# A change to a kernel

A Trainium2 kernel in raw Bass. Each change is traced through the code before it is run; then its result is given, and at the end why.

## The inputs

From the reference program:

~~~python
kernel_name = 'mk_xattn_ffn_d1_seqx_r4_2ed512'
~~~

The reference program's inputs, by name, type and shape:

~~~text
x: float32 [128, 128, 256]
ctx_1024: float32 [128, 128, 256]
L0_xattn_Wq: float32 [256, 256]
L0_xattn_Wk: float32 [256, 256]
L0_xattn_Wv: float32 [256, 256]
L0_xattn_Wo: float32 [256, 256]
L0_ffn_shared_up: float32 [2, 128, 256]
L0_ffn_shared_down: float32 [2, 256, 128]
L0_ffn_routed_up: float32 [16, 128, 256]
L0_ffn_routed_down: float32 [16, 256, 128]
L0_ffn_router_w: float32 [16, 256]
~~~

## The kernel

This version passes the check below. Parts that the changes do not touch are left out, as marked.

~~~python
import concourse.bass as bass
from concourse import mybir
from contextlib import ExitStack
F32 = mybir.dt.float32
F32R = mybir.dt.float32r
BF16 = mybir.dt.bfloat16
I32 = mybir.dt.int32
ALU = mybir.AluOpType
ACT = mybir.ActivationFunctionType
AX = mybir.AxisListType
P = 128
B, S, E = 128, 128, 256
KC = E // P
NH, HD = 16, 16
GT = 4
G = B // GT
T = GT * P
NSH, NRT, TOPK, EH = 2, 16, 4, 128
NX = NSH + NRT
HW = 2 * HD
SCALE = 1.0 / HD ** 0.5
EPS = 1e-5
RT = 512
NT = (B * S * TOPK + NRT * (RT - 1)) // RT
SETS = -(-NT // 4)
SET = 4 * RT
NU = NT + G
W = E + 2 * NRT
AHEAD = 6
ATT_BANKS = {"S": [0, 1, 2, 3], "K0": [4], "K1": [6], "Q0": [4], "Q1": [6], "VA": [4], "VB": [6], "PV": [5], "OTR": [7],
             "MT": [5], "OT": [7], "XT": [1, 2], "XT2": [1, 2], "RL": [1], "RK": [1], "OP": [0], "ST": [4, 5, 6, 7]}
FFN_BANKS = {"TR": lambda u: [0, 1], "U": lambda r: [2 + r % 2], "DN": lambda u: [4 + 2 * (u % 2), 5 + 2 * (u % 2)]}
def attention_steps():
    out = [("LN1", 0), ("NA1", 0), ("XT", 0), ("K0", 0), ("K1", 0), ("Q0", 0), ("Q1", 0), ("VA", 0), ("VB", 0), ("VA", 1), ("VB", 1),
           ("LN1", 1), ("NA1", 1), ("XT", 1), ("S", 0), ("MT", 0), ("ST", 0)]
    for n in range(B):
        g, i = divmod(n, GT)
        first, second, third, after = {
            0: (("K0", g + 1), ("K1", g + 1), ("RK", g - 2), [("R2", g - 2)]),
            1: (("Q0", g + 1), ("Q1", g + 1), ("XT2", g - 1), [("LN1", g + 2)]),
            2: (("VA", 2 * g + 2), ("VB", 2 * g + 2), ("RL", g - 1), []),
            3: (("VA", 2 * g + 3), ("VB", 2 * g + 3), ("XT", g + 2), [("LN2", g), ("R1", g - 1), ("WS", g)])}[i]
        s = TOPK * (n - 2 * GT - 1)
        out += [("S", n + 1), ("SC", s), first, ("PV", n), ("SC", s + 1)]
        if i == 2:
            out.append(("NA1", g + 2))
        out += [second, ("OTR", n)]
        if i == 0:
            out.append(("NA2", g - 1))
        out += [("SC", s + 2), third, ("OT", n), ("SC", s + 3), ("MT", n + 1), ("OP", n), ("ST", n + 1)]
        out += after
    g = G
    out += [("RK", g - 2), ("R2", g - 2), ("NA2", g - 1), ("XT2", g - 1), ("RL", g - 1), ("R1", g - 1), ("RK", g - 1), ("R2", g - 1)]
    out += [("SC", k) for k in range(TOPK * (B - 2 * GT - 1), TOPK * B)]
    last = {"SC": TOPK * B, "S": B, "MT": B, "ST": B, "VA": 2 * G, "VB": 2 * G}
    return [(name, n) for name, n in out if 0 <= n < last.get(name, B if name in ("PV", "OTR", "OT", "OP") else G)]
def ffn_units():
    out = [("S", g) for g in range(AHEAD)]
    rest = G - AHEAD
    g = AHEAD
    for t in range(NT):
        out.append(("R", t))
        while g < G and (g - AHEAD + 1) * NT <= (t + 1) * (rest + 1):
            out.append(("S", g))
            g += 1
    return out
UNITS = ffn_units()
UPS = [(u, k) for u, (kind, _) in enumerate(UNITS) for k in range(1 if kind == "R" else NSH)]
BLOCK = {n: u for u, (kind, n) in enumerate(UNITS) if kind == "R"}
def ffn_steps():
    out, up = [], 0
    for u in range(-2, NU + 1):
        if 0 <= u < NU:
            while up < len(UPS) and UPS[up][0] == u:
                out.append(("U", up))
                up += 1
        if u + 2 < NU:
            kind, n = UNITS[u + 2]
            out.append(("TR", u + 2))
            if kind == "R":
                out.append(("PAY", n))
        if 0 < u:
            out.append(("DN", u - 1))
        if u + 2 < NU and UNITS[u + 2][0] == "R":
            out.append(("WC", UNITS[u + 2][1]))
    return out
ATT = attention_steps()
FFN = ffn_steps()
def ordinals():
    count, seen = [0] * 8, {}
    for steps, banks in ((ATT, lambda name, n: ATT_BANKS.get(name, [])),
                         (FFN, lambda name, n: FFN_BANKS[name](n) if name in FFN_BANKS else [])):
        for name, n in steps:
            for b in banks(name, n):
                count[b] += 1
                seen[b, name, n] = count[b]
    return seen
NTH = ordinals()
def program(nc, x, ctx_t, wq, wk, wv, wo, wall_in, rw, out):
    es = ExitStack()
    with es:
        def sem(name):
            return es.enter_context(nc.semaphore(name))
        def sb(name, shape, dt=F32):
            return es.enter_context(nc.sbuf_tensor(name, shape, dt))
        xs = nc.dram_tensor("xs", (SETS * SET, W), F32).ap()
        yt = nc.dram_tensor("yt", (B * S * TOPK + SET, E), F32).ap()
        x2d = nc.dram_tensor("x2d", (B * S, E), F32).ap()
        yd = nc.dram_tensor("yd", (B * S, E), F32).ap()
        td = nc.dram_tensor("td", (P, 2), I32).ap()
# ... lines 111 to 121 left out
        top = sb("top", [P, GT, 8])
        rest = sb("rest", [P, GT, NRT + TOPK])
        gm = [sb(f"gm{k}", [P, GT + 1, NRT], BF16) for k in range(2)]
        key = sb("key", [P, GT, NRT])
        pk = sb("pk", [P, GT, 8])
        ones = sb("ones", [P, GT * NRT], BF16)
# ... lines 128 to 139 left out
        wall = routed.enter_context(nc.sbuf_tensor("wall", [P, NRT, 2, 2, E], F32R))
        early = ExitStack()
        def sa(name, shape, dt=F32):
            return early.enter_context(nc.sbuf_tensor(name, shape, dt))
# ... lines 144 to 151 left out
        xn = sa("xn", [P, GT, E])
        xt = sa("xt", [P, KC, T])
        km = [sa(f"km{k}", [P, KC, GT, 2, P]) for k in range(2)]
        qt = [sa(f"qt{k}", [P, KC, T]) for k in range(2)]
        vp = [sa(f"vp{k}", [P, GT, NH, HW]) for k in range(2)]
        pr = sa("pr", [P, NH, P])
        mb = sa("mb", [P, NH], BF16)
        ms = [sa(f"ms{k}", [P, 4, 32]) for k in range(2)]
        mt = [sa(f"mt{k}", [P, P], BF16) for k in range(2)]
        osb = sa("osb", [P, 4, P])
        rd = sa("rd", [P, NH])
        o = sa("o", [P, NH, HD])
        ot = sa("ot", [P, KC, P])
        stage = [sa(f"stage{k}", [P, 1, 2, E]) for k in range(2)]
        st1, mv1, ve1, rs1 = sa("st1", [P, GT, 6]), sa("mv1", [P, GT, 2]), sa("ve1", [P, GT]), sa("rs1", [P, GT])
        ng1, nb1, ng2, nb2 = (sa(k, [P, GT]) for k in ("ng1", "nb1", "ng2", "nb2"))
        st2, mv2, ve2, rs2 = sa("st2", [P, GT, 6]), sa("mv2", [P, GT, 2]), sa("ve2", [P, GT]), sa("rs2", [P, GT])
        early.close()
        late = ExitStack()
        def sc(name, shape, dt=F32):
            return late.enter_context(nc.sbuf_tensor(name, shape, dt))
        xr = [sc(f"xr{k}", [P, GT, W]) for k in range(3)]
        wt = [sc(f"wt{k}", [P, 2, 2, E], F32R) for k in range(3)]
        xh = [sc(f"xh{k}", [P, KC, T], F32R) for k in range(2)]
        xl = [sc(f"xl{k}", [P, KC, T], F32R) for k in range(2)]
        xf = [sc(f"xf{k}", [P, KC, T]) for k in range(2)]
        act = sc("act", [P, 2, NSH, T])
        hh = sc("hh", [P, 4, T], F32R)
        hl = sc("hl", [P, 4, T], F32R)
        yo = [sc(f"yo{k}", [P, GT, E]) for k in range(4)]
        yr = [sc(f"yr{k}", [P, GT, E]) for k in range(2)]
        gt = sc("gt", [P, 8, GT])
        ix = sc("ix", [P, 8, GT], I32)
        late.close()
        routed.close()
        gb = [es.enter_context(nc.sbuf_tensor(f"gb{k}", [P, GT, TOPK, E], F32)) for k in range(4)]
        rr = [es.enter_context(nc.sbuf_tensor(f"rr{k}", [P, GT, E], F32)) for k in range(4)]
        banks = [es.enter_context(nc.psum_tensor(f"A{b}", [P, 512], F32)) for b in range(8)]
        w_in, ctx_in, x_in = sem("w_in"), [sem(f"ctx_in{k}") for k in range(2)], [sem(f"x_in{k}") for k in range(2)]
        const_pool, const_dve, const_set, pool_set = sem("const_pool"), sem("const_dve"), sem("const_set"), sem("pool_set")
        fill = [sem(f"fill{b}") for b in range(8)]
        drain = [sem(f"drain{b}") for b in range(8)]
        ln1_st, ln1_mv, ln1_ve, ln1_rs, xn_ready = sem("ln1_st"), sem("ln1_mv"), sem("ln1_ve"), sem("ln1_rs"), sem("xn_ready")
        ln1_pw, ln2_pw = sem("ln1_pw"), sem("ln2_pw")
        m_hi, m_lo = sem("m_hi"), sem("m_lo")
        rd_ready, y_ready = sem("rd_ready"), sem("y_ready")
        ln2_st, ln2_mv, ln2_ve, ln2_rs, xn2_ready = sem("ln2_st"), sem("ln2_mv"), sem("ln2_ve"), sem("ln2_rs"), sem("xn2_ready")
        y_kept, x2_kept = [sem(f"y_kept{k}") for k in range(4)], [sem(f"x2_kept{k}") for k in range(4)]
        r_max, r1, r_exp, r_mask, r2, rows_set = sem("r_max"), sem("r1"), sem("r_exp"), sem("r_mask"), sem("r2"), sem("rows_set")
        sent = [sem(f"sent{k}") for k in range(4)]
        stage_in, stage_hi, stage_done = [sem(f"stage_in{k}") for k in range(2)], sem("stage_hi"), sem("stage_done")
        table, table_iota, table_set, table_out, table_in = sem("table"), sem("table_iota"), sem("table_set"), sem("table_out"), sem("table_in")
        xr_in = [sem(f"xr_in{k}") for k in range(3)]
        blank_set, emptied = sem("blank_set"), [sem(f"emptied{k}") for k in range(4)]
        wc, x_hi, paid = sem("wc"), sem("x_hi"), sem("paid")
        gelu, h_hi = sem("gelu"), sem("h_hi")
        yr_in, yr_kept = [sem(f"yr_in{k}") for k in range(2)], [sem(f"yr_kept{k}") for k in range(2)]
        put = [sem(f"put{k}") for k in range(4)]
        gb_in, rr_in = [sem(f"gb_in{k}") for k in range(4)], [sem(f"rr_in{k}") for k in range(4)]
        add_done, added, stored = sem("add_done"), sem("added"), [sem(f"stored{k}") for k in range(4)]
        block = es.enter_context(nc.Block())
        def wait(eng, s, v):
            if v > 0:
                eng.wait_ge(s, v)
        def wait_filled(eng, b, stg, n):
            eng.wait_ge(fill[b], NTH[b, stg, n])
        def wait_drained(eng, b, stg, n):
            eng.wait_ge(drain[b], NTH[b, stg, n])
        def wait_free(eng, b, stg, n):
            wait(eng, drain[b], NTH[b, stg, n] - 1)
        def run(steps, parts):
            for name, n in steps:
                if name in parts:
                    parts[name](n)
        def block_rows(table_, off):
            return table_[bass.ds(off, RT), :].rearrange("(p q) e -> p q e", q=GT)
        def token_rows(table_, g):
            return table_[g * T:(g + 1) * T, :].rearrange("(i s) e -> s i e", i=GT)
        @block.sync
        def _(sp):
            def load_x(g):
                sp.dma_start(xb[g % 4][:, :, :], x[g * GT:(g + 1) * GT, :, :].rearrange("b s e -> s b e"))\
                    .then_inc(x_in[g % 2], 16)
            def load_ctx(g):
                sp.dma_start(cg[g % 2][:, :, :], ctx_t[:, g * T:(g + 1) * T].rearrange("(c p) t -> p c t", p=P))\
                    .then_inc(ctx_in[g % 2], 16)
            def LN1(g):
                if g < 2:
                    return
                wait(sp, y_kept[g % 4], 16 * (g // 4))
                load_x(g)
            def VB(n):
                g, k = divmod(n, 2)
                if k == 1 and g + 2 < G:
                    wait_filled(sp, 6, "VB", n)
                    load_ctx(g + 2)
            def LN2(g):
                sp.wait_ge(y_ready, GT * (g + 1))
                sp.dma_start(token_rows(yd, g), xb[g % 4][:, :, :]).then_inc(y_kept[g % 4], 16)
                sp.wait_ge(xn2_ready, GT * (g + 1))
                sp.dma_start(token_rows(x2d, g), x2[g % 4][:, :, 0:E]).then_inc(x2_kept[g % 4], 16)
                if g + 5 < SETS:
                    make_empty(g + 5)
            def WS(g):
                if g + 2 < NRT:
                    sp.wait_ge(stage_done, g + 1)
                    load_weights(g + 2)
            def make_empty(k):
                rows = xs[k * SET:(k + 1) * SET, :].rearrange("(p r) w -> p r w", p=P)
                sp.dma_start(rows[:, :, 0:E], empty[:, :].unsqueeze(1).broadcast_to([P, 4 * GT, E])).then_inc(emptied[k % 4], 16)
                sp.dma_start(rows[:, :, E:W], blank[:, :, :]).then_inc(emptied[k % 4], 16)
            def load_weights(r):
                sp.dma_start(stage[r % 2][:, :, :, :], wall_in[:, NSH + r:NSH + r + 1, :, :]).then_inc(stage_in[r % 2], 16)
# ... lines 265 to 275 left out
            for k in range(5):
                make_empty(k)
            run(ATT, {"LN1": LN1, "VB": VB, "LN2": LN2, "WS": WS})
            def load_y(g):
                sp.dma_start(yr[g % 2][:, :, :], token_rows(yd, g)).then_inc(yr_in[g % 2], 16)
            def load_unit(u):
                kind, n = UNITS[u]
                if kind == "R":
                    if n == 0:
                        for k in range(4):
                            sp.wait_ge(sent[k], 16 * TOPK * B // 4)
                    sp.dma_start(xr[u % 3][:, :, :], block_rows(xs, n * RT)).then_inc(xr_in[u % 3], 16)
                else:
                    sp.dma_start(xr[u % 3][:, :, 0:E], token_rows(x2d, n)).then_inc(xr_in[u % 3], 16)
                    if n < 2:
                        load_y(n)
            for k in range(4):
                sp.wait_ge(y_kept[k], 16 * (G // 4))
                sp.wait_ge(x2_kept[k], 16 * (G // 4))
            for u in range(3):
                load_unit(u)
            sp.wait_ge(table_set, 1)
            sp.dma_start(td, tab[:, :]).then_inc(table_out, 16)
            sp.wait_ge(table_out, 16)
            sp.dma_start(flat[0:1, :], td.rearrange("(o p) k -> o (p k)", o=1)).then_inc(table_in, 16)
            def DN(u):
                kind, n = UNITS[u]
                if kind == "S":
                    for b in FFN_BANKS["DN"](u):
                        wait_drained(sp, b, "DN", u)
                    sp.dma_start(token_rows(yd, n), yr[n % 2][:, :, :]).then_inc(yr_kept[n % 2], 16)
                    if 0 < n < G - 1:
                        sp.wait_ge(yr_kept[(n - 1) % 2], 16 * ((n - 1) // 2 + 1))
                        load_y(n + 1)
            def TR(u):
                if u + 3 < NU:
                    wait_filled(sp, 1, "TR", u)
                    kind, n = UNITS[u]
                    if kind == "R":
                        sp.wait_ge(paid, 2 * (n + 1))
                    load_unit(u + 3)
            run(FFN, {"TR": TR, "DN": DN})
            for k in range(4):
                sp.wait_ge(put[k], 16 * GT * len(range(k, NT, 4)))
            for k in range(2):
                sp.wait_ge(yr_kept[k], 16 * (G // 2))
            def load_gathered(g):
                sp.dma_start(gb[g % 4][:, :, :, :].rearrange("p i k e -> p (i k e)"),
                             yt[g * P * GT * TOPK:(g + 1) * P * GT * TOPK, :].rearrange("(p r) e -> p (r e)", p=P))\
                    .then_inc(gb_in[g % 4], 16)
            def load_rest(g):
                sp.dma_start(rr[g % 4][:, :, :], token_rows(yd, g)).then_inc(rr_in[g % 4], 16)
            for g in range(4):
                load_gathered(g)
                load_rest(g)
            for g in range(G):
                sp.wait_ge(added, g + 1)
                sp.dma_start(token_rows(out, g), rr[g % 4][:, :, :]).then_inc(stored[g % 4], 16)
                if g + 4 < G:
                    load_gathered(g + 4)
                if 0 < g < G - 3:
                    sp.wait_ge(stored[(g - 1) % 4], 16 * ((g - 1) // 4 + 1))
                    load_rest(g + 3)
            for k in range(4):
                sp.wait_ge(stored[k], 16 * (G // 4))
        @block.tensor
        def _(pe):
            mm, tr = nc.tensor.matmul, nc.tensor.transpose
            def project(b, w, c, src, cols=slice(0, T)):
                for k in range(KC):
                    ins = mm(banks[b][:, :], w[:, k, c * P:(c + 1) * P], src[:, k, cols], start=k == 0, stop=k == KC - 1)
                ins.then_inc(fill[b], 1)
            def K0(g):
                pe.wait_ge(ctx_in[g % 2], 16 * (g // 2 + 1))
                wait_free(pe, 4, "K0", g)
                project(4, wks, 0, cg[g % 2])
            def K1(g):
                wait_free(pe, 6, "K1", g)
                project(6, wks, 1, cg[g % 2])
            def Q0(g):
                wait_drained(pe, 1, "XT", g)
                wait_drained(pe, 2, "XT", g)
                wait_free(pe, 4, "Q0", g)
                project(4, wqs, 0, xt)
            def Q1(g):
                wait_free(pe, 6, "Q1", g)
                project(6, wqs, 1, xt)
            def values(n, half, b, stg):
                g, k = divmod(n, 2)
                i = 2 * k + half
                wait_free(pe, b, stg, n)
                for c in range(KC):
                    ins = mm(banks[b][:, 0:E], cg[g % 2][:, c, i * P:(i + 1) * P], wvs[:, c, :], start=c == 0, stop=c == KC - 1)
                ins.then_inc(fill[b], 1)
            def VA(n):
                values(n, 0, 4, "VA")
            def VB(n):
                values(n, 1, 6, "VB")
            def XT(g):
                wait_free(pe, 1, "XT", g)
                wait_free(pe, 2, "XT", g)
                for i in range(GT):
                    pe.wait_ge(xn_ready, g * GT + i + 1)
                    for c in range(KC):
                        ins = tr(banks[1 + c][:, i * P:(i + 1) * P], xn[:, i, c * P:(c + 1) * P], ident[:, :])
                        if i == GT - 1:
                            ins.then_inc(fill[1 + c], 1)
# ... lines 383 to 398 left out
            def MT(n):
                pe.wait_ge(m_lo, n + 1)
                wait_free(pe, 5, "MT", n)
                tr(banks[5][:, 0:P], ms[n % 2][:, :, :].rearrange("p b k -> p (b k)"), ident[:, :])\
                    .then_inc(fill[5], 1)
# ... lines 404 to 419 left out
            def PV(n):
                g, i = divmod(n, GT)
                stg = "VA" if i % 2 == 0 else "VB"
                wait_drained(pe, 4 if i % 2 == 0 else 6, stg, 2 * g + i // 2)
                wait_free(pe, 5, "PV", n)
                for b in range(4):
# ... lines 426 to 431 left out
            def OTR(n):
                wait_drained(pe, 5, "PV", n)
                wait_free(pe, 7, "OTR", n)
                for b in range(4):
                    ins = tr(banks[7][:, b * P:(b + 1) * P], osb[:, b, :], ident[:, :])
                ins.then_inc(fill[7], 1)
            def OT(n):
                wait_drained(pe, 7, "OTR", n)
                flat = o[:, :, :].rearrange("p h d -> p (h d)")
                for c in range(KC):
                    ins = tr(banks[7][:, c * P:(c + 1) * P], flat[:, c * P:(c + 1) * P], ident[:, :])
                ins.then_inc(fill[7], 1)
            def OP(n):
                wait_drained(pe, 7, "OT", n)
                wait_free(pe, 0, "OP", n)
                for c in range(KC):
                    ins = mm(banks[0][:, 0:E], ot[:, c, :], wos[:, c, :], start=c == 0, stop=c == KC - 1)
                ins.then_inc(fill[0], 1)
            def XT2(g):
                wait_free(pe, 1, "XT2", g)
                wait_free(pe, 2, "XT2", g)
                for i in range(GT):
                    pe.wait_ge(xn2_ready, g * GT + i + 1)
                    for c in range(KC):
                        ins = tr(banks[1 + c][:, i * P:(i + 1) * P], x2[g % 4][:, i, c * P:(c + 1) * P], ident[:, :])
                        if i == GT - 1:
                            ins.then_inc(fill[1 + c], 1)
            def RL(g):
                wait_drained(pe, 1, "XT2", g)
                wait_drained(pe, 2, "XT2", g)
                wait_free(pe, 1, "RL", g)
                for i in range(GT):
                    for c in range(KC):
                        ins = mm(banks[1][:, i * NRT:(i + 1) * NRT], t32[:, c, i * P:(i + 1) * P], wr[:, c, :],
                                 start=c == 0, stop=c == KC - 1)
                ins.then_inc(fill[1], 1)
# ... lines 468 to 478 left out
            pe.wait_ge(w_in, 96)
            run(ATT, {"K0": K0, "K1": K1, "Q0": Q0, "Q1": Q1, "VA": VA, "VB": VB, "XT": XT, "S": Sc, "MT": MT, "ST": ST,
                      "PV": PV, "OTR": OTR, "OT": OT, "OP": OP, "XT2": XT2, "RL": RL, "RK": RK})
            def TR(u):
                pe.wait_ge(xr_in[u % 3], 16 * (u // 3 + 1))
                for c in range(KC):
                    wait_free(pe, c, "TR", u)
                for c in range(KC):
                    for q in range(GT):
                        ins = tr(banks[c][:, q * P:(q + 1) * P], xr[u % 3][:, q, c * P:(c + 1) * P], ident[:, :])
                    ins.then_inc(fill[c], 1)
            def U(r):
                u, part = UPS[r]
                kind, n = UNITS[u]
                b = 2 + r % 2
                for c in range(KC):
                    wait_drained(pe, c, "TR", u)
                wait_free(pe, b, "U", r)
                if kind == "R":
                    pe.wait_ge(wc, n + 1)
                    w = wt[n % 3]
                    passes = [(w[:, 0, kw, c * P:(c + 1) * P], m[n % 2][:, c, :])
                              for c in range(KC) for kw, m in ((0, xh), (0, xl), (1, xh))]
                else:
                    w = wsh[:, part, 0, :]
                    passes = [(w[:, c * P:(c + 1) * P], xf[n % 2][:, c, :]) for c in range(KC)]
                for k, (wgt, m) in enumerate(passes):
                    ins = mm(banks[b][:, :], wgt, m, start=k == 0, stop=k == len(passes) - 1)
                ins.then_inc(fill[b], 1)
            def DN(u):
                kind, n = UNITS[u]
                if kind == "R":
                    wait_drained(pe, 2 + UPS.index((u, 0)) % 2, "U", UPS.index((u, 0)))
                else:
                    for k in range(NSH):
                        r = UPS.index((u, k))
                        wait_drained(pe, 2 + r % 2, "U", r)
                own = FFN_BANKS["DN"](u)
                for b in own:
                    wait_free(pe, b, "DN", u)
                for q in range(GT):
                    dst = banks[own[q // 2]][:, (q % 2) * E:(q % 2 + 1) * E]
                    tok = slice(q * P, (q + 1) * P)
                    if kind == "R":
                        w = wt[n % 3][:, 1, :, :]
                        passes = [(h[:, n % 4, tok], w[:, kw, :]) for h, kw in ((hh, 0), (hl, 0), (hh, 1))]
                    else:
                        passes = [(act[:, n % 2, k, tok], wsh[:, k, 1, :]) for k in range(NSH)]
                    for k, (h, w) in enumerate(passes):
                        ins = mm(dst, h, w, start=k == 0, stop=k == len(passes) - 1)
                    if q % 2 == 1:
                        ins.then_inc(fill[own[q // 2]], 1)
            run(FFN, {"TR": TR, "U": U, "DN": DN})
        @block.scalar
        def _(act_e):
            ac = nc.scalar.activation
            def keys(g, c, b, stg):
                wait_filled(act_e, b, stg, g)
                src = banks[b][:, :].rearrange("p (i t) -> p i t", i=GT)
                for e in range(2):
                    ins = ac(km[g % 2][:, c, :, e, :], src, ACT.Copy, scale=mask[:, e:e + 1])
                ins.then_inc(drain[b], 1)
            def K0(g):
                keys(g, 0, 4, "K0")
            def K1(g):
                keys(g, 1, 6, "K1")
            def Q0(g):
                wait_filled(act_e, 4, "Q0", g)
                ac(qt[g % 2][:, 0, :], banks[4][:, :], ACT.Copy).then_inc(drain[4], 1)
            def Q1(g):
                wait_filled(act_e, 6, "Q1", g)
                ac(qt[g % 2][:, 1, :], banks[6][:, :], ACT.Copy).then_inc(drain[6], 1)
            def XT(g):
                for c in range(KC):
                    wait_filled(act_e, 1 + c, "XT", g)
                    ac(xt[:, c, :], banks[1 + c][:, :], ACT.Copy).then_inc(drain[1 + c], 1)
            def XT2(g):
                for c in range(KC):
                    wait_filled(act_e, 1 + c, "XT2", g)
                    ac(t32[:, c, :], banks[1 + c][:, :], ACT.Copy).then_inc(drain[1 + c], 1)
            def ST(n):
                for b in range(4):
                    wait_filled(act_e, 4 + b, "ST", n)
                    ac(pr[:, 4 * b:4 * b + 4, :].rearrange("p h s -> p (h s)"), banks[4 + b][:, :], ACT.Exp, scale=SCALE)\
                        .then_inc(drain[4 + b], 1)
            def PV(n):
                wait_filled(act_e, 5, "PV", n)
                ac(osb[:, :, :].rearrange("p b s -> p (b s)"), banks[5][:, :], ACT.Copy).then_inc(drain[5], 1)
            def OT(n):
                wait_filled(act_e, 7, "OT", n)
                ac(ot[:, :, :].rearrange("p c s -> p (c s)"), banks[7][:, 0:E], ACT.Copy).then_inc(drain[7], 1)
            def R1(g):
                wait_drained(act_e, 1, "RL", g)
                wait(act_e, r1, 6 * g)
                ac(ex[:, :, :], ls[:, :, :], ACT.Exp).then_inc(r_exp, 1)
            def NA1(g):
                act_e.wait_ge(ln1_rs, g + 1)
                if g > 0:
                    wait_filled(act_e, 1, "XT", g - 1)
                    wait_filled(act_e, 2, "XT", g - 1)
                for i in range(GT):
                    ac(xn[:, i, :], xb[g % 4][:, i, :], ACT.Identity, bias=nb1[:, i:i + 1], scale=rs1[:, i:i + 1])\
                        .then_inc(xn_ready, 1)
            def NA2(g):
                act_e.wait_ge(ln2_rs, g + 1)
                wait(act_e, sent[g % 4], 16 * TOPK * GT * (g // 4))
                wait(act_e, x2_kept[g % 4], 16 * (g // 4))
                for i in range(GT):
                    ac(x2[g % 4][:, i, 0:E], xb[g % 4][:, i, :], ACT.Identity, bias=nb2[:, i:i + 1], scale=rs2[:, i:i + 1])\
                        .then_inc(xn2_ready, 1)
            act_e.wait_ge(const_set, 1)
            run(ATT, {"NA1": NA1, "NA2": NA2, "K0": K0, "K1": K1, "Q0": Q0, "Q1": Q1, "XT": XT, "XT2": XT2, "ST": ST, "PV": PV, "OT": OT, "R1": R1})
            def WC(t):
                if t == 0:
                    act_e.wait_ge(table_in, 16)
                if t >= 3:
                    wait_filled(act_e, FFN_BANKS["DN"](BLOCK[t - 3])[1], "DN", BLOCK[t - 3])
                k = 2 * (t % P) + t // P
                e = act_e.value_load(flat[0:1, k:k + 1], min_val=0, max_val=NRT - 1)
                ac(wt[t % 3][:, :, :, :].rearrange("p a b e -> p (a b e)"),
                   wall[:, bass.ds(e, 1), :, :, :].rearrange("p n a b e -> p (n a b e)"), ACT.Copy).then_inc(wc, 1)
            def TR(u):
                kind, n = UNITS[u]
                for c in range(KC):
                    wait_filled(act_e, c, "TR", u)
                    if kind == "R":
                        ac(xh[n % 2][:, c, :], banks[c][:, :], ACT.Copy).then_inc(x_hi, 1)
                    else:
                        ac(xf[n % 2][:, c, :], banks[c][:, :], ACT.Copy).then_inc(drain[c], 1)
            def U(r):
# ... lines 609 to 614 left out
                else:
                    ac(act[:, n % 2, part, :], b[:, :], ACT.Gelu).then_inc(drain[2 + r % 2], 1)
            def DN(u):
                kind, n = UNITS[u]
                if kind == "R":
                    b = FFN_BANKS["DN"](u)[0]
                    wait_filled(act_e, b, "DN", u)
                    act_e.wait_ge(paid, 2 * (n + 1))
                    wait(act_e, put[n % 4], 16 * GT * (n // 4))
                    for q in range(2):
                        ins = ac(yo[n % 4][:, q, :], banks[b][:, q * E:(q + 1) * E], ACT.Copy, scale=gt[:, n % 8, q:q + 1])
                    ins.then_inc(drain[b], 1)
            run(FFN, {"WC": WC, "TR": TR, "U": U, "DN": DN})
        @block.vector
        def _(dve):
# ... lines 630 to 663 left out
            def values(n, half, b, stg):
                g, k = divmod(n, 2)
                wait_filled(dve, b, stg, n)
                v.tensor_copy(vp[g % 2][:, 2 * k + half, :, 0:HD], banks[b][:, 0:E].rearrange("p (h d) -> p h d", h=NH))\
                    .then_inc(drain[b], 1)
            def VA(n):
                values(n, 0, 4, "VA")
            def VB(n):
                values(n, 1, 6, "VB")
# ... lines 673 to 684 left out
            def OTR(n):
                wait_filled(dve, 7, "OTR", n)
                src = banks[7][:, :].rearrange("p (h w) -> p h w", h=NH)
                v.reciprocal(rd[:, :], src[:, :, HD]).then_inc(rd_ready, 1)
                dve.wait_ge(rd_ready, n + 1)
                v.tensor_tensor(o[:, :, :], src[:, :, 0:HD], rd[:, :].unsqueeze(2).broadcast_to([P, NH, HD]), ALU.mult)\
                    .then_inc(drain[7], 1)
            def MT(n):
                wait_filled(dve, 5, "MT", n)
                v.tensor_copy(mt[n % 2][:, :], banks[5][:, 0:P]).then_inc(drain[5], 1)
            def OP(n):
                g, i = divmod(n, GT)
                wait_filled(dve, 0, "OP", n)
                v.tensor_tensor(xb[g % 4][:, i, :], banks[0][:, 0:E], xb[g % 4][:, i, :], ALU.add).then_inc(drain[0], 1)
                wait_drained(dve, 0, "OP", n)
                v.bn_stats(st2[:, i, :], xb[g % 4][:, i, :]).then_inc(y_ready, 1)
            def LN2(g):
                dve.wait_ge(y_ready, GT * (g + 1))
                wait(dve, ln2_rs, g)
                for i in range(GT):
                    ins = v.bn_aggr(mv2[:, i, :], st2[:, i, :])
                ins.then_inc(ln2_mv, 1)
            def RL(g):
                lg = banks[1][:, 0:GT * NRT].rearrange("p (i r) -> p i r", i=GT)
                wait_filled(dve, 1, "RL", g)
                v.reduce_max(lmax[:, :], lg, AX.X).then_inc(r_max, 1)
                dve.wait_ge(r_max, g + 1)
                v.tensor_tensor(ls[:, :, :], lg, lmax[:, :].unsqueeze(2).broadcast_to([P, GT, NRT]), ALU.subtract)\
                    .then_inc(drain[1], 1)
            def payload(g):
                return x2[g % 4][:, :, E:W].rearrange("p i (r c) -> p i r c", c=2)
            def R1(g):
                done = [6 * g]
                def link(ins):
                    done[0] += 1
                    ins.then_inc(r1, 1)
                    dve.wait_ge(r1, done[0])
                pb = prob[g % 2]
                dve.wait_ge(r_exp, g + 1)
# ... lines 724 to 731 left out
                for i in range(GT):
                    ins = v.match_replace(rest[:, i, :], top[:, i, :], pb[:, i, :], -9.0)
                link(ins)
                v.tensor_scalar(gm[g % 2][:, 0:GT, :], rest[:, :, 0:NRT], 0.0, None, ALU.is_lt).then_inc(r_mask, 1)
            def R2(g):
                done = [10 * g]
                def link(ins):
                    done[0] += 1
                    ins.then_inc(r2, 1)
                    dve.wait_ge(r2, done[0])
                wait_filled(dve, 1, "RK", g)
                rk = banks[1][:, 0:(GT + 1) * NRT].rearrange("p (i r) -> p i r", i=GT + 1)
                each = [P, GT, NRT]
                link(v.tensor_tensor(key[:, :, :], rk[:, 0:GT, :], base[:, :].unsqueeze(1).broadcast_to(each), ALU.add))
                v.tensor_tensor(base[:, :], rk[:, GT, :], base[:, :], ALU.add).then_inc(drain[1], 1)
                wait_drained(dve, 1, "RK", g)
                v.tensor_tensor(over[:, :, :], key[:, :, :], bound[:, :].unsqueeze(1).broadcast_to(each), ALU.is_ge)
                link(v.tensor_tensor(cross[:, :], base[:, :], bound[:, :], ALU.is_gt))
                link(v.tensor_tensor_scan(taken[:, 1:1 + NRT], one16[:, :], cross[:, :], taken[:, 0:1], ALU.mult, ALU.add))
                v.tensor_tensor(pages[:, g, :], taken[:, 1:1 + NRT], cross[:, :], ALU.mult)
                link(v.scalar_tensor_tensor(move[:, :], taken[:, 0:NRT], float(RT), bound[:, :], ALU.mult, ALU.subtract))
                v.tensor_copy(taken[:, 0:1], taken[:, NRT:1 + NRT])
                v.scalar_tensor_tensor(bound[:, :], cross[:, :], float(RT), bound[:, :], ALU.mult, ALU.add)
                v.tensor_tensor(key[:, :, :], key[:, :, :], shift[:, :].unsqueeze(1).broadcast_to(each), ALU.add)
                link(v.tensor_tensor(move[:, :], move[:, :], shift[:, :], ALU.subtract))
                v.tensor_tensor(cross[:, :], cross[:, :], move[:, :], ALU.mult)
                link(v.tensor_tensor(over[:, :, :], over[:, :, :], move[:, :].unsqueeze(1).broadcast_to(each), ALU.mult))
                v.tensor_tensor(shift[:, :], shift[:, :], cross[:, :], ALU.add)
                link(v.tensor_tensor(key[:, :, :], key[:, :, :], over[:, :, :], ALU.add))
                link(v.scalar_tensor_tensor(key[:, :, :], key[:, :, :], 1.0, gm[g % 2][:, 0:GT, :], ALU.add, ALU.mult))
                v.tensor_tensor_scan(place[:, :], ones[:, :], gm[g % 2][:, 0:GT, :].rearrange("p i r -> p (i r)"),
                                     place0[:, g:g + 1], ALU.mult, ALU.add)
                for i in range(GT):
                    ins = v.max(pk[:, i, :], key[:, i, :])
                link(ins)
                v.tensor_copy(payload(g)[:, :, :, 1], place[:, :].rearrange("p (i r) -> p i r", i=GT)).then_inc(rows_set, 1)
                link(v.tensor_scalar(idx[:, g * GT:(g + 1) * GT, :], pk[:, :, 0:TOPK], -1.0, None, ALU.add))
            def WS(g):
                if g < NRT:
                    s = stage[g % 2][:, :, :, :]
                    dve.wait_ge(stage_in[g % 2], 16 * (g // 2 + 1))
                    hi, lo = wall[:, g:g + 1, :, 0, :], wall[:, g:g + 1, :, 1, :]
                    v.tensor_copy(hi, s).then_inc(stage_hi, 1)
                    dve.wait_ge(stage_hi, g + 1)
                    v.tensor_tensor(lo, s, hi.bitcast(F32), ALU.subtract).then_inc(stage_done, 1)
            run(ATT, {"LN1": LN1, "VA": VA, "VB": VB, "S": Sc, "OTR": OTR, "MT": MT, "OP": OP, "LN2": LN2, "RL": RL, "R1": R1,
                      "R2": R2, "WS": WS})
            done = [0]
            def link(ins):
                done[0] += 1
                ins.then_inc(table, 1)
                dve.wait_ge(table, done[0])
            dve.wait_ge(table_iota, 2)
            for c in range(2):
# ... lines 786 to 788 left out
            v.tensor_copy(tab[:, :], owner[:, :]).then_inc(table_set, 1)
            def TR(u):
                kind, n = UNITS[u]
                for c in range(KC if kind == "R" else 0):
                    dve.wait_ge(x_hi, KC * n + c + 1)
                    v.tensor_tensor(xl[n % 2][:, c, :], banks[c][:, :], xh[n % 2][:, c, :].bitcast(F32), ALU.subtract)\
                        .then_inc(drain[c], 1)
            def U(r):
                u, part = UPS[r]
                kind, n = UNITS[u]
                b = 2 + r % 2
                if kind == "R":
                    dve.wait_ge(gelu, n + 1)
                    v.tensor_copy(hh[:, n % 4, :], banks[b][:, :]).then_inc(h_hi, 1)
                    dve.wait_ge(h_hi, n + 1)
                    v.tensor_tensor(hl[:, n % 4, :], banks[b][:, :], hh[:, n % 4, :].bitcast(F32), ALU.subtract)\
                        .then_inc(drain[b], 1)
            def DN(u):
                kind, n = UNITS[u]
                own = FFN_BANKS["DN"](u)
                if kind == "R":
                    wait_filled(dve, own[1], "DN", u)
                    dve.wait_ge(paid, 2 * (n + 1))
                    wait(dve, put[n % 4], 16 * GT * (n // 4))
                    for q in range(2, 4):
                        ins = v.tensor_scalar(yo[n % 4][:, q, :], banks[own[1]][:, (q - 2) * E:(q - 1) * E],
                                              gt[:, n % 8, q:q + 1], None, ALU.mult)
                    ins.then_inc(drain[own[1]], 1)
                else:
                    dve.wait_ge(yr_in[n % 2], 16 * (n // 2 + 1))
                    for k, b in enumerate(own):
                        wait_filled(dve, b, "DN", u)
                        y2 = yr[n % 2][:, 2 * k:2 * k + 2, :].rearrange("p q e -> p (q e)")
                        v.tensor_tensor(y2, banks[b][:, :], y2, ALU.add).then_inc(drain[b], 1)
            run(FFN, {"TR": TR, "U": U, "DN": DN})
            for g in range(G):
                p = g % 4
                dve.wait_ge(gb_in[p], 16 * (g // 4 + 1))
                dve.wait_ge(rr_in[p], 16 * (g // 4 + 1))
                pair = [gb[p][:, :, k:k + 2, :].rearrange("p i k e -> p i (k e)") for k in (0, 2)]
                v.tensor_tensor(pair[0], pair[0], pair[1], ALU.add).then_inc(add_done, 1)
                dve.wait_ge(add_done, 2 * g + 1)
                v.tensor_tensor(rr[p][:, :, :], rr[p][:, :, :], gb[p][:, :, 0, :], ALU.add).then_inc(add_done, 1)
                dve.wait_ge(add_done, 2 * g + 2)
                v.tensor_tensor(rr[p][:, :, :], rr[p][:, :, :], gb[p][:, :, 1, :], ALU.add).then_inc(added, 1)
        @block.gpsimd
        def _(pool):
            q = nc.gpsimd
            q.memset(ident[:, :], 0.0).then_inc(pool_set, 1)
            q.memset(lower[:, :], 1.0).then_inc(pool_set, 1)
            q.memset(sel32[:, :, :], 0.0).then_inc(pool_set, 1)
            q.iota(place0[:, :], pattern=[[GT * TOPK * P, G]], base=-1, channel_multiplier=GT * TOPK,
                   allow_small_or_imprecise_dtypes=True).then_inc(pool_set, 1)
            q.iota(page_of[:, :], pattern=[[P, 2]], base=1, channel_multiplier=1,
                   allow_small_or_imprecise_dtypes=True).then_inc(table_iota, 1)
            q.iota(names[:, :], pattern=[[1, NRT]], base=0, channel_multiplier=0,
                   allow_small_or_imprecise_dtypes=True).then_inc(table_iota, 1)
            q.iota(blank[:, :, :], pattern=[[1, 4 * GT], [0, 2 * NRT]], base=B * S * TOPK, channel_multiplier=4 * GT,
                   allow_small_or_imprecise_dtypes=True).then_inc(blank_set, 1)
            q.memset(empty[:, :], 0.0).then_inc(blank_set, 1)
            pool.wait_ge(pool_set, 4)
            q.affine_select(out=ident[:, :], in_=ident[:, :], compare_op=ALU.not_equal, fill=1.0,
                            base=0, pattern=[[-1, P]], channel_multiplier=1).then_inc(const_pool, 1)
            q.affine_select(out=lower[:, :], in_=lower[:, :], compare_op=ALU.is_gt, fill=0.0,
                            base=0, pattern=[[1, P]], channel_multiplier=-1).then_inc(const_pool, 1)
            for k in range(8):
                q.affine_select(out=sel32[:, :, :], in_=sel32[:, :, :], compare_op=ALU.not_equal, fill=-1.0,
                                base=-(32 * (k // 2) + 4 * (k % 2)), pattern=[[-1, 4], [0, P]], channel_multiplier=1)\
                    .then_inc(pool_set if k < 7 else const_pool, 1)
                if k < 7:
                    pool.wait_ge(pool_set, 5 + k)
            def LN1(g):
                pool.wait_ge(ln1_mv, g + 1)
                wait(pool, xn_ready, GT * g)
                q.tensor_scalar(ve1[:, :], mv1[:, :, 1], EPS, None, ALU.add).then_inc(ln1_ve, 1)
                q.tensor_scalar(ng1[:, :], mv1[:, :, 0], -1.0, None, ALU.mult).then_inc(ln1_ve, 1)
                pool.wait_ge(ln1_ve, 2 * (g + 1))
# ... lines 866 to 868 left out
            def LN2(g):
                pool.wait_ge(ln2_mv, g + 1)
                wait(pool, xn2_ready, GT * g)
                q.tensor_scalar(ve2[:, :], mv2[:, :, 1], EPS, None, ALU.add).then_inc(ln2_ve, 1)
                q.tensor_scalar(ng2[:, :], mv2[:, :, 0], -1.0, None, ALU.mult).then_inc(ln2_ve, 1)
                pool.wait_ge(ln2_ve, 2 * (g + 1))
# ... lines 875 to 877 left out
            def SC(s):
                n, k = divmod(s, TOPK)
                g, i = divmod(n, GT)
                if s % (GT * TOPK) == 0:
                    for j in range(5) if g == 0 else [g + 4]:
                        pool.wait_ge(emptied[j % 4], 32 * (j // 4 + 1))
                pool.wait_ge(rows_set, 2 * (g + 1))
# ... lines 885 to 892 left out
            pool.wait_ge(const_dve, 3)
            run(ATT, {"LN1": LN1, "LN2": LN2, "SC": SC})
            def PAY(t):
                u = BLOCK[t]
                pool.wait_ge(xr_in[u % 3], 16 * (u // 3 + 1))
                if t == 0:
                    pool.wait_ge(table_in, 16)
                wait(pool, put[t % 4], 16 * GT * (t // 4 - 1))
                k = 2 * (t % P) + t // P
                e = pool.value_load(flat[0:1, k:k + 1], min_val=0, max_val=NRT - 1)
                pay = xr[u % 3][:, :, E:W].rearrange("p q (r c) -> p c q r", c=2)
                q.tensor_copy(gt[:, t % 8, :].unsqueeze(2), pay[:, 0, :, bass.ds(e, 1)]).then_inc(paid, 1)
                q.tensor_copy(ix[:, t % 8, :].unsqueeze(2), pay[:, 1, :, bass.ds(e, 1)]).then_inc(paid, 1)
            def DN(u):
                kind, n = UNITS[u]
                if kind == "R":
                    for b in FFN_BANKS["DN"](u):
                        wait_drained(pool, b, "DN", u)
                    for k in range(GT):
                        q.indirect_dma_start(yt, bass.IndirectOffsetOnAxis(ap=ix[:, n % 8, k:k + 1], axis=0),
                                             yo[n % 4][:, k, :], None).then_inc(put[n % 4], 16)
            run(FFN, {"PAY": PAY, "DN": DN})
def laid_out(inputs):
    import numpy as np
    def c(a):
        return np.ascontiguousarray(a)
    def heads(w):
        w = np.asarray(w).reshape(4, 2, 2, HD, E).transpose(1, 0, 2, 3, 4)
        return c(w.reshape(E, E).T)
    up = np.concatenate([np.asarray(inputs["L0_ffn_shared_up"]), np.asarray(inputs["L0_ffn_routed_up"])])
    down = np.concatenate([np.asarray(inputs["L0_ffn_shared_down"]), np.asarray(inputs["L0_ffn_routed_down"])])
    up = up.reshape(NX, EH, KC, P).transpose(3, 0, 2, 1).reshape(P, NX, KC * EH)
    down = down.transpose(2, 0, 1)
    return {
        "wq": heads(inputs["L0_xattn_Wq"]),
        "wk": heads(inputs["L0_xattn_Wk"]),
        "wv": c(np.asarray(inputs["L0_xattn_Wv"]).T),
        "wo": c(np.asarray(inputs["L0_xattn_Wo"]).T),
        "wall": c(np.stack([up, down], axis=2)),
        "rw": c(np.asarray(inputs["L0_ffn_router_w"]).T),
    }
def kernel(**inputs):
# ... lines 935 to 941 left out
    args = [nc.dram_tensor(f"in_{k}", a.shape, mybir.dt.from_np(a.dtype), kind="ExternalInput").ap()
            for k, a in arrays.items()]
    out = nc.dram_tensor("out", (B, S, E), F32, kind="ExternalOutput").ap()
    program(nc, *args, out.rearrange("b s e -> (b s) e"))
    r = run_bass_kernel_spmd(nc, [{f"in_{k}": a for k, a in arrays.items()}], core_ids=[0])
    return r.results[0]["out"]
~~~

## The check

Each version is built for the chip and then run in the instruction-level simulator with its race detector on. The run must end, and the outputs must be finite and agree with the reference within bounds. A version can fail by a data race, a semaphore race, a deadlock, NaN or inf, wrong values, a read of memory that it has not written, or a refusal by the build. The simulator fills memory that was never written with NaN and refuses most reads of bytes that still belong to an earlier tile.

## Change 1, to the kernel above

~~~diff
--- before.py
+++ after.py
@@ -27,6 +27,7 @@
 NU = NT + G
 W = E + 2 * NRT
 AHEAD = 6
+LATE = 8
 ATT_BANKS = {"S": [0, 1, 2, 3], "K0": [4], "K1": [6], "Q0": [4], "Q1": [6], "VA": [4], "VB": [6], "PV": [5], "OTR": [7],
              "MT": [5], "OT": [7], "XT": [1, 2], "XT2": [1, 2], "RL": [1], "RK": [1], "OP": [0], "ST": [4, 5, 6, 7]}
 FFN_BANKS = {"TR": lambda u: [0, 1], "U": lambda r: [2 + r % 2], "DN": lambda u: [4 + 2 * (u % 2), 5 + 2 * (u % 2)]}
@@ -56,19 +57,20 @@
     return [(name, n) for name, n in out if 0 <= n < last.get(name, B if name in ("PV", "OTR", "OT", "OP") else G)]
 def ffn_units():
     out = [("S", g) for g in range(AHEAD)]
-    rest = G - AHEAD
+    rest = G - AHEAD - LATE
     g = AHEAD
     for t in range(NT):
         out.append(("R", t))
-        while g < G and (g - AHEAD + 1) * NT <= (t + 1) * (rest + 1):
+        while g < G - LATE and (g - AHEAD + 1) * NT <= (t + 1) * (rest + 1):
             out.append(("S", g))
             g += 1
-    return out
+    return out + [("S", n) for n in range(G - LATE, G)]
 UNITS = ffn_units()
+ORDER = sorted(range(G), key=lambda g: ((g + 1) / (G - LATE) if g < G - LATE else (g - G + LATE + 1.5) / (LATE + 1), g))
 UPS = [(u, k) for u, (kind, _) in enumerate(UNITS) for k in range(1 if kind == "R" else NSH)]
 BLOCK = {n: u for u, (kind, n) in enumerate(UNITS) if kind == "R"}
 def ffn_steps():
-    out, up = [], 0
+    out, up, done = [], 0, 0
     for u in range(-2, NU + 1):
         if 0 <= u < NU:
             while up < len(UPS) and UPS[up][0] == u:
@@ -81,9 +83,16 @@
                 out.append(("PAY", n))
         if 0 < u:
             out.append(("DN", u - 1))
+            if UNITS[u - 1] == ("R", NT - 1):
+                out.append(("OPEN", 0))
+            if u - 1 >= NU - LATE:
+                upto = ORDER.index(UNITS[u - 1][1])
+                while done <= upto:
+                    out.append(("SUM", done))
+                    done += 1
         if u + 2 < NU and UNITS[u + 2][0] == "R":
             out.append(("WC", UNITS[u + 2][1]))
-    return out
+    return out + [("SUM", f) for f in range(done, G)]
 ATT = attention_steps()
 FFN = ffn_steps()
 def ordinals():
@@ -170,10 +179,10 @@
         late = ExitStack()
         def sc(name, shape, dt=F32):
             return late.enter_context(nc.sbuf_tensor(name, shape, dt))
-        xr = [sc(f"xr{k}", [P, GT, W]) for k in range(3)]
         wt = [sc(f"wt{k}", [P, 2, 2, E], F32R) for k in range(3)]
         xh = [sc(f"xh{k}", [P, KC, T], F32R) for k in range(2)]
         xl = [sc(f"xl{k}", [P, KC, T], F32R) for k in range(2)]
+        xr = [sc(f"xr{k}", [P, GT, W]) for k in range(3)]
         xf = [sc(f"xf{k}", [P, KC, T]) for k in range(2)]
         act = sc("act", [P, 2, NSH, T])
         hh = sc("hh", [P, 4, T], F32R)
@@ -185,7 +194,7 @@
         late.close()
         routed.close()
         gb = [es.enter_context(nc.sbuf_tensor(f"gb{k}", [P, GT, TOPK, E], F32)) for k in range(4)]
-        rr = [es.enter_context(nc.sbuf_tensor(f"rr{k}", [P, GT, E], F32)) for k in range(4)]
+        rr = [es.enter_context(nc.sbuf_tensor(f"rr{k}", [P, GT, E], F32)) for k in range(6)]
         banks = [es.enter_context(nc.psum_tensor(f"A{b}", [P, 512], F32)) for b in range(8)]
         w_in, ctx_in, x_in = sem("w_in"), [sem(f"ctx_in{k}") for k in range(2)], [sem(f"x_in{k}") for k in range(2)]
         const_pool, const_dve, const_set, pool_set = sem("const_pool"), sem("const_dve"), sem("const_set"), sem("pool_set")
@@ -207,8 +216,8 @@
         gelu, h_hi = sem("gelu"), sem("h_hi")
         yr_in, yr_kept = [sem(f"yr_in{k}") for k in range(2)], [sem(f"yr_kept{k}") for k in range(2)]
         put = [sem(f"put{k}") for k in range(4)]
-        gb_in, rr_in = [sem(f"gb_in{k}") for k in range(4)], [sem(f"rr_in{k}") for k in range(4)]
-        add_done, added, stored = sem("add_done"), sem("added"), [sem(f"stored{k}") for k in range(4)]
+        gb_in, rr_in = [sem(f"gb_in{k}") for k in range(4)], [sem(f"rr_in{k}") for k in range(6)]
+        add_done, added, stored = sem("add_done"), sem("added"), [sem(f"stored{k}") for k in range(6)]
         block = es.enter_context(nc.Block())
         def wait(eng, s, v):
             if v > 0:
@@ -300,11 +309,11 @@
             sp.dma_start(flat[0:1, :], td.rearrange("(o p) k -> o (p k)", o=1)).then_inc(table_in, 16)
             def DN(u):
                 kind, n = UNITS[u]
-                if kind == "S":
+                if kind == "S" and n < G - LATE:
                     for b in FFN_BANKS["DN"](u):
                         wait_drained(sp, b, "DN", u)
                     sp.dma_start(token_rows(yd, n), yr[n % 2][:, :, :]).then_inc(yr_kept[n % 2], 16)
-                    if 0 < n < G - 1:
+                    if 0 < n < G - LATE - 1:
                         sp.wait_ge(yr_kept[(n - 1) % 2], 16 * ((n - 1) // 2 + 1))
                         load_y(n + 1)
             def TR(u):
@@ -314,30 +323,33 @@
                     if kind == "R":
                         sp.wait_ge(paid, 2 * (n + 1))
                     load_unit(u + 3)
-            run(FFN, {"TR": TR, "DN": DN})
-            for k in range(4):
-                sp.wait_ge(put[k], 16 * GT * len(range(k, NT, 4)))
-            for k in range(2):
-                sp.wait_ge(yr_kept[k], 16 * (G // 2))
-            def load_gathered(g):
-                sp.dma_start(gb[g % 4][:, :, :, :].rearrange("p i k e -> p (i k e)"),
+            def load_gathered(f):
+                g = ORDER[f]
+                sp.dma_start(gb[f % 4][:, :, :, :].rearrange("p i k e -> p (i k e)"),
                              yt[g * P * GT * TOPK:(g + 1) * P * GT * TOPK, :].rearrange("(p r) e -> p (r e)", p=P))\
-                    .then_inc(gb_in[g % 4], 16)
-            def load_rest(g):
-                sp.dma_start(rr[g % 4][:, :, :], token_rows(yd, g)).then_inc(rr_in[g % 4], 16)
-            for g in range(4):
-                load_gathered(g)
-                load_rest(g)
-            for g in range(G):
-                sp.wait_ge(added, g + 1)
-                sp.dma_start(token_rows(out, g), rr[g % 4][:, :, :]).then_inc(stored[g % 4], 16)
-                if g + 4 < G:
-                    load_gathered(g + 4)
-                if 0 < g < G - 3:
-                    sp.wait_ge(stored[(g - 1) % 4], 16 * ((g - 1) // 4 + 1))
-                    load_rest(g + 3)
-            for k in range(4):
-                sp.wait_ge(stored[k], 16 * (G // 4))
+                    .then_inc(gb_in[f % 4], 16)
+            def load_rest(f):
+                sp.dma_start(rr[f % 6][:, :, :], token_rows(yd, ORDER[f])).then_inc(rr_in[f % 6], 16)
+            def OPEN(_):
+                for k in range(4):
+                    sp.wait_ge(put[k], 16 * GT * len(range(k, NT, 4)))
+                for k in range(2):
+                    sp.wait_ge(yr_kept[k], 16 * ((G - LATE) // 2))
+                for f in range(6):
+                    if f < 4:
+                        load_gathered(f)
+                    load_rest(f)
+            def SUM(f):
+                sp.wait_ge(added, f + 1)
+                sp.dma_start(token_rows(out, ORDER[f]), rr[f % 6][:, :, :]).then_inc(stored[f % 6], 16)
+                if f + 4 < G:
+                    load_gathered(f + 4)
+                if f > 0 and f + 5 < G:
+                    sp.wait_ge(stored[(f - 1) % 6], 16 * ((f - 1) // 6 + 1))
+                    load_rest(f + 5)
+            run(FFN, {"TR": TR, "DN": DN, "OPEN": OPEN, "SUM": SUM})
+            for k in range(6):
+                sp.wait_ge(stored[k], 16 * len(range(k, G, 6)))
         @block.tensor
         def _(pe):
             mm, tr = nc.tensor.matmul, nc.tensor.transpose
@@ -815,22 +827,32 @@
                                               gt[:, n % 8, q:q + 1], None, ALU.mult)
                     ins.then_inc(drain[own[1]], 1)
                 else:
-                    dve.wait_ge(yr_in[n % 2], 16 * (n // 2 + 1))
+                    if n < G - LATE:
+                        y = yr[n % 2]
+                        dve.wait_ge(yr_in[n % 2], 16 * (n // 2 + 1))
+                    else:
+                        f = ORDER.index(n)
+                        y = rr[f % 6]
+                        dve.wait_ge(rr_in[f % 6], 16 * (f // 6 + 1))
                     for k, b in enumerate(own):
                         wait_filled(dve, b, "DN", u)
-                        y2 = yr[n % 2][:, 2 * k:2 * k + 2, :].rearrange("p q e -> p (q e)")
+                        y2 = y[:, 2 * k:2 * k + 2, :].rearrange("p q e -> p (q e)")
                         v.tensor_tensor(y2, banks[b][:, :], y2, ALU.add).then_inc(drain[b], 1)
-            run(FFN, {"TR": TR, "U": U, "DN": DN})
-            for g in range(G):
-                p = g % 4
+            def SUM(g):
+                p, h = g % 4, g % 6
                 dve.wait_ge(gb_in[p], 16 * (g // 4 + 1))
-                dve.wait_ge(rr_in[p], 16 * (g // 4 + 1))
+                dve.wait_ge(rr_in[h], 16 * (g // 6 + 1))
+                if ORDER[g] >= G - LATE:
+                    u = UNITS.index(("S", ORDER[g]))
+                    for b in FFN_BANKS["DN"](u):
+                        wait_drained(dve, b, "DN", u)
                 pair = [gb[p][:, :, k:k + 2, :].rearrange("p i k e -> p i (k e)") for k in (0, 2)]
                 v.tensor_tensor(pair[0], pair[0], pair[1], ALU.add).then_inc(add_done, 1)
                 dve.wait_ge(add_done, 2 * g + 1)
-                v.tensor_tensor(rr[p][:, :, :], rr[p][:, :, :], gb[p][:, :, 0, :], ALU.add).then_inc(add_done, 1)
+                v.tensor_tensor(rr[h][:, :, :], rr[h][:, :, :], gb[p][:, :, 0, :], ALU.add).then_inc(add_done, 1)
                 dve.wait_ge(add_done, 2 * g + 2)
-                v.tensor_tensor(rr[p][:, :, :], rr[p][:, :, :], gb[p][:, :, 1, :], ALU.add).then_inc(added, 1)
+                v.tensor_tensor(rr[h][:, :, :], rr[h][:, :, :], gb[p][:, :, 1, :], ALU.add).then_inc(added, 1)
+            run(FFN, {"TR": TR, "U": U, "DN": DN, "SUM": SUM})
         @block.gpsimd
         def _(pool):
             q = nc.gpsimd
~~~

### Trace

1. The hunks, in order.
 - `LATE = 8`.
 - `ffn_units`: shared units 24..31 move to the end of `UNITS`. `ORDER` is new.
 - `ffn_steps`: adds `OPEN` and `SUM`, so `FFN` changes.
 - `late` stack: `xr` moves behind `wt`, `xh`, `xl`.
 - `rr`, `rr_in` and `stored` go from 4 to 6.
 - sync: `DN` handles only n < 24. The final phase becomes `OPEN` and `SUM`, with `gb[f % 4]` and `rr[f % 6]`.
 - vector: `DN` for n >= 24 adds into `rr`, and the final loop becomes `SUM`.

2. Unit list. G = 32, NT = 73712 // 512 = 143, NU = 175, `rest` = 18. S0..S5 are units 0..5. S23 needs 18*143 = 2574 <= 19(t+1), so it follows t = 135. That gives 6 + 143 + 18 = 167 units, with R142 as unit 166. S24..S31 are units 167..174. The length 175 matches NU and every S appears once.

3. `ORDER`. The late keys are 1.5/9, 2.5/9 and so on; the early keys are (g+1)/24. Ties (3 with 24, 11 with 27, 19 with 30) go to the smaller g. The result is 0,1,2,3,24,4,5,25,6,7,8,26,9,10,11,27,12,13,28,14,15,16,29,17,18,19,30,20,21,31,22,23. Late groups sit at f = 4,7,11,15,18,22,26,29. It is a permutation of 32.

4. Steps. At u = 167: U of 167, TR 169, DN 166, OPEN. At u = 168: U of 168, TR 170, DN 167, SUM 0..4. Then SUM 5..7 follow DN 168, 8..11 follow DN 169, 12..15, 16..18, 19..22, 23..26, and 27..29 follow DN 174. SUM 30 and 31 are appended. `ordinals` gives OPEN and SUM no banks, since neither name is in `FFN_BANKS`. Fill and drain counts therefore still match the instructions issued.

5. Memory under `gb` and `rr`. Question: does OPEN write bytes still used by the S tail? `gb` is 4 × 16 KiB = 64 KiB and `rr` is 6 × 4 KiB = 24 KiB. `wall` is 16*4*256*4 = 64 KiB. With `wall` first in `routed`, `gb` covers `wall` and `rr` covers the first 24 KiB of `late`. The new order there is `wt` at 0..12 KiB, `xh` 12..20, `xl` 20..28, `xr` from 28. So `rr` ends inside `xl` (exactly after `xl0`), and `xr`, `xf`, `act`, `yo`, `yr` are untouched. In the old order `xr` would have lain beneath it. Lines 128 to 139 are left out; whether `routed` holds anything before `wall`, such as `wsh`, cannot be seen.

6. Are the last accesses to `wall`, `wt`, `xh` and `xl` ordered before OPEN? OPEN has `sp.wait_ge(put[k], 16 * GT * len(range(k, NT, 4)))` for all k. The puts of block 142 follow `wait_drained(pool, b, "DN", u)` on both banks of unit 166. Those drains follow the fills of PE's DN(166), the last reader of `wt`. PE matmuls complete in program order, so U(166), which reads `xh` and `xl`, is finished too. `pe.wait_ge(wc, n + 1)` with n = 142 covers ACT's last read of `wall`. DVE's read of `xh` is covered by the TR drain that PE waits for. Steps after OPEN are all S units, which use `xf`, `act`, `wsh` and `xr`. The chain is complete.

7. DRAM. `yt` is read by `load_gathered` only after all puts. `load_rest` for g < 24 needs the updated `yd`: `yr_kept[k]` >= 16*12 = 192. Early S units give 12 stores per parity, all issued before OPEN since S23 precedes R142. For g >= 24 only attention writes `yd`, covered by the earlier `y_kept` waits. `load_y` now ends at n = 23, loaded in DN of n = 22 (0 < 22 < 23), and DVE's last `yr_in` wait is for n = 23. The counts agree.

8. `rr` slot reuse. `load_rest(f + 5)` writes slot (f-1) % 6. It is preceded by `sp.wait_ge(stored[(f - 1) % 6], 16 * ((f - 1) // 6 + 1))`. At f = 1: `stored[0]` >= 16, then load 6 into slot 0. At f = 13: `stored[0]` >= 48 (f = 0, 6, 12), then load 18. At f = 26: `stored[1]` >= 80 (f = 1,7,13,19,25), then load 31 into slot 1. OPEN loads 0..5 and SUM loads 6..31, one each. No two loads of one slot are in flight together, so no other increment can meet the waits. The final waits are 96, 96, 80, 80, 80, 80, equal to the stores.

9. `gb` reuse. `load_gathered(f + 4)` follows `added` >= f + 1. The last DVE instruction of SUM(f) carries that increment and is the last reader of `gb[f % 4]`. The pair add is finished by the `add_done` wait. `gb_in` >= 16*(g//4 + 1) matches. This closes.

10. DVE late `DN`. Can it wait for a load that needs a later SUM? S24: f = 4, slot 4, from OPEN. S25: f = 7 needs `load_rest(7)` from sync SUM(2), after DVE SUM(2), which precedes DN 168. S26: f = 11 needs SUM(6), and SUM has run to 7. S27: f = 15 needs 10, with 11 run. S28: f = 18 needs 13, with 15 run. S29: 22 needs 17, with 18 run. S30: 26 needs 21, with 22 run. S31: 29 needs 24, with 26 run. Each is issued beforehand.

11. Cycles with the sync queue. OPEN stalls sync until the puts of unit 166, which depend on PE, ACT, DVE and Pool through DN 166. Their `xr` loads were issued by TR(163). After OPEN, sync TR(170) needs PE TR(170), whose `xr_in` was issued in TR(167) at u = 165. Banks 0 and 1 are drained by ACT alone for S units. PE DN(169) waits for banks 6 and 7, drained by DVE DN(167), which needs only OPEN. PE TR(171) precedes PE DN(168) and was loaded in sync TR(168). After TR(171) sync has nothing but SUM. Every wait points backwards.

12. Late sums in data terms. DN adds PSUM into `rr` and increments `drain[b]`. SUM then has `wait_drained(dve, b, "DN", u)` on both banks before its read-modify-write. The Trainium skill's vector-engine page warns that the drain between operations does not make a same-engine read after write safe; these waits and the two `add_done` waits supply the semaphore. `add_done` gets two increments per SUM, matching 2g+1 and 2g+2. The output store waits for `added`, which comes after both.

13. Removed waits and operands. Late `DN` on sync drops the drain waits along with its `yd` store, so nothing is left unguarded. The late `y2` operand keeps one PSUM input and one SBUF input, with 512 fp32 per bank half. For consecutive late units, `act[n % 2]` and `xf[n % 2]` are reused at distance 2. PE issues DN(167) before U(169), and ACT copies on the fill of U(169). U(167) likewise precedes TR(169). Lines 609 to 614 are left out. Semaphores number about 107.

14. Weighing. No printed line gives an unordered access, a missing increment or a wrong group. The riskiest new access is the DMA of OPEN into `gb` and `rr` while units 167..174 still compute. It closes on the full `put` wait together with the moved `xr` line. The remaining doubt is the unseen part of the `routed` allocation. The forecast is that the check passes.

Verdict before the run: it passes the check (chance of passing: 88 in 100).

### Result

The version passed the check. It also gave the right result on a Trainium2 chip.

## Why change 1 passed

A near version failed with a data race:

~~~text
RaceCondition: Single-core race (core 0)
WRITE(rr3) without proper synchronization with prior op READ(xr0) which is PE instruction #14011, but this WRITE is only synchronized with PE instructions through #13986. The current op is SDMA packets on HWDGE queue of SP (qSPDynamicHW) engines 0,1,2,3,4,5,6,7,8,9,10,11,12,13,14,15 (#452 on engine 0).
Prior Instruction I-20827 :  PE Matmult wait:S[drain1]>=427 out=[dt.float32@A0_set:[[512, 128], [1, 128]]] in=[dt.float32@ident_set:[[128, 128], [1, 128]], dt.float32@xr0_set:[[1152, 128], [1, 128]]] start_tensor_calc=True stop_tensor_calc=True is_transpose=True tile_size=(128, 128) tile_position=(0, 0) 
[cut]
~~~

From that version to this one:

~~~diff
--- before.py
+++ after.py
@@ -181,7 +181,7 @@
             return late.enter_context(nc.sbuf_tensor(name, shape, dt))
         wt = [sc(f"wt{k}", [P, 2, 2, E], F32R) for k in range(3)]
-        xr = [sc(f"xr{k}", [P, GT, W]) for k in range(3)]
         xh = [sc(f"xh{k}", [P, KC, T], F32R) for k in range(2)]
         xl = [sc(f"xl{k}", [P, KC, T], F32R) for k in range(2)]
+        xr = [sc(f"xr{k}", [P, GT, W]) for k in range(3)]
         xf = [sc(f"xf{k}", [P, KC, T]) for k in range(2)]
         act = sc("act", [P, 2, NSH, T])
~~~

The likeliest break is the move of `load_gathered` and `load_rest` into `OPEN`, which writes `gb` and `rr` while units 167 to 174 still compute. Under `late`, the order `wt` 12 KiB, `xh` 8 KiB, `xl` 8 KiB, then `xr` puts the 24 KiB of `rr` over `wt`, `xh` and `xl0` only. The routed units alone use those, and `sp.wait_ge(put[k], 16 * GT * len(range(k, NT, 4)))` waits for the last of them.

The near version has `xr` straight after `wt`. There `rr0` to `rr2` fill the 12 KiB of `wt`, and `rr3` lands on `xr0`, the pair that the message names. The PE transpose waits for `drain1` >= 427. Bank 1 gets 256 attention steps, so `TR(u)` waits for 256 + u, which makes u = 171, the late shared unit in `xr[171 % 3]`. Its transpose comes after `DN(166)` on PE, and no wait in `OPEN` reaches past unit 166: the message has #14011 against a synchronised #13986. `rr4` and `rr5` likely met `xr` too.

The rule, from the code and the message: bytes shared by lifetime need their last user ordered before the new write, here by a wait that covers the last reader. The `put` waits do this for `wt`, `xh` and `xl`, never for `xr`.

The trace in hindsight. Steps 5 and 6 decided it: the byte map, and the `put` chain back to the last readers of the routed buffers. Step 14 names the same access and the moved `xr` line.

Step 13 is false in "512 fp32 per bank half": `y2` holds 2*256 = 512 values, which is a whole bank. Its "ACT copies on the fill of U(169)" is false as well: for a shared unit ACT runs `ACT.Gelu` there. Neither touches the verdict.

Step 5 left open whether something in lines 128 to 139 shifts `wall`. The message's overlap of `rr3` with `xr0` agrees with the assumed base, and the pass shows no harmful shift. The recounts of `ORDER`, slots, 192, and 107 semaphores hold.

To carry over. When a final phase is moved up beside running work, lay out in bytes the buffers that reuse closed allocations, and check for each one beneath them that the opening wait covers its last reader, including readers in units not yet run.
